# A change to a kernel

A Trainium2 kernel in Tile for eight cores. Each change is traced through the code before it is run; then its result is given, and at the end why.

## The reference

~~~python
import numpy as np
import jax
import jax.numpy as jnp
def _softmax(x, axis=-1):
    return jax.nn.softmax(x, axis=axis)
def _gelu(x):
    return jax.nn.gelu(x, approximate=True)
def _silu(x):
    return jax.nn.silu(x)
def _sigmoid(x):
    return jax.nn.sigmoid(x)
def _layernorm(x, axis=-1, eps=1e-05):
    m = jnp.mean(x, axis=axis, keepdims=True)
    v = jnp.var(x, axis=axis, keepdims=True)
    return (x - m) / jnp.sqrt(v + eps)
def _scatter_add(tgt, idx, src, axis=0):
    return tgt.at[idx].add(src)
def _segment_sum(src, seg, n):
    return jax.ops.segment_sum(src, seg, n)
kernel_name = 'mk_xattn_ffn_d1_seqx_r8_d5d75f'
def setup_float32(seed: int=0):
    np.random.seed(seed)
    _w = jnp.asarray
    def _rec_inputs():
        import jax
        import jax.numpy as jnp
        _rk = jax.random.key(0)
        x = -0.0002928 + 1 * jax.random.normal(jax.random.fold_in(_rk, 1), (8, 56, 128), jnp.float32)
        _lenS = 56 - jax.random.randint(jax.random.fold_in(_rk, 7), (8,), 0, max(1, 56 // 4) + 1, jnp.int32)
        _lenS2 = 1500 - jax.random.randint(jax.random.fold_in(_rk, 8), (8,), 0, max(1, 1500 // 4) + 1, jnp.int32)
        _ctx_1024P = jax.random.normal(jax.random.fold_in(_rk, 11), (8, 16, 128), jnp.float32)
        _ctx_1024c = jax.random.dirichlet(jax.random.fold_in(_rk, 511), 0.3 * jnp.ones((16,), jnp.float32), (8, 1500))
        _ctx_1024t = jnp.einsum('bsk,bkd->bsd', _ctx_1024c, _ctx_1024P)
        _ctx_1024t = _ctx_1024t * jax.lax.rsqrt(jnp.mean(jnp.square(_ctx_1024t)) + 1e-12) * 0.953939
        ctx_1024 = -1.39393e-06 + 0.999914 * (_ctx_1024t + 0.3 * jax.random.normal(jax.random.fold_in(_rk, 611), (8, 1500, 128), jnp.float32))
        return (x, ctx_1024)
    x, ctx_1024 = _rec_inputs()
    def _L0_xattn_setup():
        import jax, jax.numpy as jnp
        import numpy as np
        HEADS = 16
        DIM_HEAD = 64
        QUERY_DIM = 128
        INNER = HEADS * DIM_HEAD
        SCALE = DIM_HEAD ** (-0.5)
        key = jax.random.key(0)
        ks = jax.random.split(key, 6)
        B, N, M = (2, 256, 256)
        x = jax.random.normal(ks[0], (B, N, QUERY_DIM), dtype=jnp.float32)
        context = jax.random.normal(ks[1], (B, M, QUERY_DIM), dtype=jnp.float32)
        s = QUERY_DIM ** (-0.5)
        Wq = jax.random.normal(ks[2], (QUERY_DIM, INNER), dtype=jnp.float32) * s
        Wk = jax.random.normal(ks[3], (QUERY_DIM, INNER), dtype=jnp.float32) * s
        Wv = jax.random.normal(ks[4], (QUERY_DIM, INNER), dtype=jnp.float32) * s
        Wo = jax.random.normal(ks[5], (INNER, QUERY_DIM), dtype=jnp.float32) * INNER ** (-0.5)
        return {'x': x, 'context': context, 'Wq': Wq, 'Wk': Wk, 'Wv': Wv, 'Wo': Wo}
    _L0_xattn_all = _L0_xattn_setup()
    _L0_xattn_in = {k: v for k, v in _L0_xattn_all.items() if k in ('Wq', 'Wk', 'Wv', 'Wo')}
    del _L0_xattn_all
    def _L0_ffn_setup():
        import jax, jax.numpy as jnp
        import numpy as np
        T, Z, D_DIM = (8, 256, 128)
        N_EXP, P_SLOT, H = (64, 32, 128)
        LN_EPS = 1e-05
        key = jax.random.key(0)
        k = jax.random.split(key, 5)
        s = 0.02
        return {'x': jax.random.normal(k[0], (T, Z, D_DIM), dtype=jnp.float32), 'phi_w': jax.random.normal(k[1], (N_EXP * P_SLOT, D_DIM), dtype=jnp.float32) * s, 'phi_b': jax.random.normal(k[2], (N_EXP * P_SLOT,), dtype=jnp.float32) * s, 'expert_w': jax.random.normal(k[3], (N_EXP, D_DIM, H), dtype=jnp.float32) * s, 'expert_b': jax.random.normal(k[4], (N_EXP, H), dtype=jnp.float32) * s}
    _L0_ffn_all = _L0_ffn_setup()
    _L0_ffn_in = {k: v for k, v in _L0_ffn_all.items() if k in ('phi_w', 'phi_b', 'expert_w', 'expert_b')}
    del _L0_ffn_all
    return {'x': x, 'ctx_1024': ctx_1024, 'L0_xattn_Wq': _L0_xattn_in['Wq'], 'L0_xattn_Wk': _L0_xattn_in['Wk'], 'L0_xattn_Wv': _L0_xattn_in['Wv'], 'L0_xattn_Wo': _L0_xattn_in['Wo'], 'L0_ffn_phi_w': _L0_ffn_in['phi_w'], 'L0_ffn_phi_b': _L0_ffn_in['phi_b'], 'L0_ffn_expert_w': _L0_ffn_in['expert_w'], 'L0_ffn_expert_b': _L0_ffn_in['expert_b']}
def reference_float32(x, ctx_1024, L0_xattn_Wq, L0_xattn_Wk, L0_xattn_Wv, L0_xattn_Wo, L0_ffn_phi_w, L0_ffn_phi_b, L0_ffn_expert_w, L0_ffn_expert_b):
    import jax
    import jax.numpy as jnp
    def _L0_xattn_ref(x, context, Wq, Wk, Wv, Wo):
        import jax, jax.numpy as jnp
        import numpy as np
        HEADS = 16
        DIM_HEAD = 64
        QUERY_DIM = 128
        INNER = HEADS * DIM_HEAD
        SCALE = DIM_HEAD ** (-0.5)
        B, N, _ = x.shape
        M = context.shape[1]
        q = (x @ Wq).reshape(B, N, HEADS, DIM_HEAD)
        k = (context @ Wk).reshape(B, M, HEADS, DIM_HEAD)
        v = (context @ Wv).reshape(B, M, HEADS, DIM_HEAD)
        sim = jnp.einsum('bihd,bjhd->bhij', q, k) * SCALE
        attn = jax.nn.softmax(sim, axis=-1)
        out = jnp.einsum('bhij,bjhd->bihd', attn, v)
        out = out.reshape(B, N, INNER)
        return out @ Wo
    def _L0_ffn_ref(x, phi_w, phi_b, expert_w, expert_b):
        import jax, jax.numpy as jnp
        import numpy as np
        T, Z, D_DIM = (8, 256, 128)
        N_EXP, P_SLOT, H = (64, 32, 128)
        LN_EPS = 1e-05
        t, z, d = x.shape
        n = expert_w.shape[0]
        p = phi_w.shape[0] // n
        logits = (jnp.einsum('tzd,ed->tze', x, phi_w) + phi_b).reshape(t, z, n, p)
        D = jax.nn.softmax(logits, axis=3)
        C = jax.nn.softmax(logits, axis=2)
        X_tilde = jnp.einsum('tznp,tzd->npd', D, x)
        X_tilde = jnp.clip(X_tilde, -33000.0, 65000.0)
        mu = jnp.mean(X_tilde, axis=-1, keepdims=True)
        var = jnp.mean(jnp.square(X_tilde - mu), axis=-1, keepdims=True)
        X_tilde = (X_tilde - mu) * jax.lax.rsqrt(var + LN_EPS)
        X_tilde = jnp.tanh(X_tilde)
        Y_tilde = jnp.einsum('npd,ndH->npH', X_tilde, expert_w) + expert_b[:, None, :]
        Y = jnp.einsum('tznp,npH->tzH', C, Y_tilde)
        return Y
    x = x + _L0_xattn_ref(_layernorm(x, axis=-1), ctx_1024, L0_xattn_Wq, L0_xattn_Wk, L0_xattn_Wv, L0_xattn_Wo)
    x = x + _L0_ffn_ref(_layernorm(x, axis=-1), L0_ffn_phi_w, L0_ffn_phi_b, L0_ffn_expert_w, L0_ffn_expert_b)
    return x
_drawn_inputs = setup_float32
def setup_float32(seed=0):
    import zlib
    import numpy as np
    out = dict(_drawn_inputs(seed))
    spreads = {}
    factors = {'L0_ffn_phi_w': 2.776, 'L0_ffn_phi_b': 29.937}
    for name, (base, spread) in spreads.items():
        noise = np.random.default_rng([zlib.crc32(name.encode()), seed]).standard_normal(out[name].shape)
        drawn = base * np.exp(spread * noise) if base else spread * noise
        out[name] = jnp.asarray(drawn.astype(out[name].dtype))
    for name, factor in factors.items():
        out[name] = (out[name] * factor).astype(out[name].dtype)
    return out
def setup_inputs():
    return {k: jnp.asarray(v).astype(jnp.bfloat16) for k, v in setup_float32(0).items()}
def reference(**inputs):
    out = reference_float32(**{k: v.astype(jnp.float32) for k, v in inputs.items()})
    return jax.tree.map(lambda v: v.astype(jnp.bfloat16), out)
~~~

## The kernel

This version passes the check below.

~~~python
import numpy as np
import ml_dtypes
import concourse.bass as bass
from concourse import mybir
AF = mybir.ActivationFunctionType
ALU = mybir.AluOpType
AX = mybir.AxisListType
F32 = mybir.dt.float32
BF = mybir.dt.bfloat16
ET_ = mybir.EngineType
EIGHT = ("core_a", "core_b", "hbm")
G = [list(range(8))]
SAFE_SUM = 1e18
def input_shard_spec():
    return {
        "x": (EIGHT, None, None),
        "ctx_1024": (EIGHT, None, None),
        "L0_ffn_phi_w": (EIGHT, None),
        "L0_ffn_phi_b": (EIGHT,),
        "L0_ffn_expert_w": (EIGHT, None, None),
        "L0_ffn_expert_b": (EIGHT, None),
    }
def consts_array():
    s = np.arange(128)
    sel = (s[:, None] % 32 == s[None, :] % 32) * 1.0
    exp_of = np.zeros((128, 256))
    for n in range(8):
        exp_of[n, 32 * n:32 * n + 32] = 1.0
    sel_n = (s[:, None] // 32 == np.arange(4)[None, :]) * 1.0
    return np.concatenate([sel, exp_of, sel_n], axis=1).astype(ml_dtypes.bfloat16)
def kernel(tc, ins, outs):
    nc = tc.nc
    V, S, P, T = nc.vector, nc.scalar, nc.gpsimd, nc.tensor
    x_d = ins["x"][0]
    ctx_d = ins["ctx_1024"][0].rearrange("(p a) d -> p a d", p=125)
    wq_d, wk_d, wv_d = ins["L0_xattn_Wq"], ins["L0_xattn_Wk"], ins["L0_xattn_Wv"]
    wo_d = ins["L0_xattn_Wo"].rearrange("(j p) d -> p j d", p=128)
    phi_d = ins["L0_ffn_phi_w"].rearrange("(b p) d -> p b d", p=128)
    ew_d = ins["L0_ffn_expert_w"].rearrange("n d h -> d n h")
    table = nc.inline_tensor(consts_array(), "consts_tab")
    out_d = outs[0].rearrange("a p d -> p a d")
    with tc.sbuf_pool(name="cst", bufs=1) as cst, tc.sbuf_pool(name="wk", bufs=1) as wk, \
            tc.sbuf_pool(name="pp", bufs=6) as ppool, \
            tc.psum_pool(name="ps", bufs=2) as ps:
        def ps_s(dt=F32):
            return ps.tile([128, 2, 512 if dt == F32 else 1024], dt, tag="s", name="ps_s")
        def ps_o(dt=F32):
            return ps.tile([128, 512 if dt == F32 else 1024], dt, tag="o", name="ps_o")
        def ps_m(dt=F32):
            return ps.tile([128, 512 if dt == F32 else 1024], dt, tag="m", name="ps_m")
        def mm(out, lhsT, rhs, start=True, stop=True, **kw):
            return T.matmul(out, lhsT=lhsT, rhs=rhs, start=start, stop=stop, **kw)
        x_sb = cst.tile([56, 128], BF, name="x_sb")
        wq = [cst.tile([128, 512], BF, name=f"wq{h}") for h in range(2)]
        wkk = [cst.tile([128, 512], BF, name=f"wk{h}") for h in range(2)]
        ctx = [cst.tile([125, 4, 128], BF, name=f"ctx{c}") for c in range(3)]
        wv = cst.tile([128, 1024], BF, name="wv")
        wo = cst.tile([128, 8, 128], BF, name="wo")
        phi = cst.tile([128, 2, 128], BF, name="phi")
        ew = cst.tile([128, 8, 128], BF, name="ew")
        eb = cst.tile([8, 128], BF, name="eb")
        phib = cst.tile([1, 256], BF, name="phib")
        phib2 = cst.tile([2, 128], BF, name="phib2")
        con = cst.tile([128, 388], BF, name="con")
        sel, exp_of, sel_n = con[:, 0:128], con[0:8, 128:384], con[:, 384:388]
        ones = cst.tile([128, 448], BF, name="ones")
        epsc = cst.tile([128, 1], F32, name="epsc")
        neghalf = cst.tile([128, 1], F32, name="neghalf")
        chk = cst.tile([128, 8], F32, name="chk")
        halves = cst.tile([128, 192], BF, name="halves")
        ident = cst.tile([128, 128], BF, name="ident")
        ph_mine = cst.tile([128, 258], BF, name="ph_mine")
        ph_all = cst.tile([128, 8, 258], BF, name="ph_all")
        xn_all = cst.tile([128, 8, 56], BF, name="xn_all")
        y0_all = cst.tile([128, 8, 128], BF, name="y0_all")
        y1_all = cst.tile([128, 8, 128], BF, name="y1_all")
        ok_all = cst.tile([128, 8, 1], BF, name="ok_all")
        it = cst.tile([1, 1], mybir.dt.int32, name="it")
        o_all = cst.tile([56, 8, 128], BF, name="o_all")
        wkT = [wk.tile([128, 4, 128], BF, name=f"wkT{h}") for h in range(2)]
        qT = [wk.tile([128, 4, 56], BF, name=f"qT{h}") for h in range(2)]
        identf = cst.tile([56, 56], F32, name="identf")
        qp = [wk.tile([128, 2, 224], BF, name=f"qp{h}") for h in range(2)]
        ctxT = [wk.tile([128, 4, 125], BF, name=f"ctxT{c}") for c in range(3)]
        oT = [wk.tile([128, 448], BF, name=f"oT{h}") for h in range(2)]
        at = [wk.tile([128, 224], BF, name=f"at{h}") for h in range(2)]
        def stats(src, tg):
            st = wk.tile([56, 6], F32, name=f"st_{tg}")
            V.bn_stats(st[:], src)
            mv = wk.tile([56, 2], F32, name=f"mv_{tg}")
            V.bn_aggr(mv[:], st[:])
            return mv
        def rstd_rows(mv, tg, dt=F32):
            ln = wk.tile([56, 1], F32, name=f"ln_{tg}")
            S.activation(ln[:], mv[:, 1:2], AF.Ln, bias=epsc[0:56, :])
            rs = wk.tile([56, 1], dt, name=f"rs_{tg}")
            S.activation(rs[:], ln[:], AF.Exp, scale=-0.5)
            return rs
        def wv_mms(pv, h, s):
            for j in range(4):
                col = (8 * h + 2 * j + s) * 64
                mm(pv[64 * s:64 * s + 64, 56 * j:56 * j + 56], wv[:, col:col + 64], oT[h][:, 224 * s + 56 * j:224 * s + 56 * j + 56])
        def wo_mms(py, h):
            if h == 0:
                mm(py[0:56, 0:128], ident[0:56, 0:56], x_sb[:], True, False)
            for j in range(4):
                mm(py[0:56, 0:128], at[h][:, 56 * j:56 * j + 56], wo[:, 4 * h + j, :], False, h == 1 and j == 3)
        def moe(cc, sems, safe, finish_attention, get_py, check_sums=None):
            tg = "s" if safe else "f"
            def tile(shape, dt, name):
                return wk.tile(shape, dt, name=f"{name}_{tg}")
            def warm(n, cols=448):
                for i in range(0 if safe else n):
                    mm(spare[0][:, 0, 0:cols], ident[:], ones[:, 0:cols])
            def bias_e(b):
                mm(pl[b][0:112, :].rearrange("p (i q n) -> p i q n", i=4, n=4), ones[0:1, 0:112],
                   phib[:, 128 * b:128 * b + 128].rearrange("o (n q) -> o q n", n=4).unsqueeze(1).to_broadcast([1, 4, 32, 4]), True, False)
            spare = [ps_s()]
            pl = [ps_o(), ps_o()]
            finish_attention()
            py = get_py()
            bias_e(0)
            bias_e(1)
            pe = ps_s()
            def bias_c(i):
                mm(pe[:, i, 0:448].rearrange("p (a t) -> p a t", a=8), ident[:],
                   ph_all[:, 4 * i:4 * i + 4, 256:258].unsqueeze(3).to_broadcast([128, 4, 2, 56]), True, False)
            bias_c(0)
            bias_c(1)
            x1 = tile([56, 128], F32, "x1")
            mv = stats(py[0:56, 0:128], "b" + tg)
            rs1 = rstd_rows(mv, "b" + tg, BF)
            S.preload_act_table_set("exp_and_others")
            xc1 = tile([56, 128], BF, "xc1")
            V.tensor_scalar(out=xc1[:], in0=py[0:56, 0:128], scalar1=mv[:, 0:1], scalar2=None, op0=ALU.subtract)
            pt = ps_m(BF)
            T.transpose(pt[:, 0:56], xc1[:], ident[0:56, 0:56])
            mm(spare[0][:, 1, 0:56], rs1[:, 0:1].to_broadcast([56, 128]), ident[0:56, 0:56])
            warm(2)
            xcT = tile([128, 56], BF, "xcT")
            V.tensor_copy(xcT[:], pt[:, 0:56])
            xn_mine = tile([128, 56], BF, "xn_mine")
            V.tensor_tensor(out=xn_mine[:], in0=xcT[:], in1=spare[0][:, 1, 0:56], op=ALU.mult)
            V.tensor_copy(x1[:], py[0:56, 0:128])
            inc = cc.remote_dma_broadcast_einops(xn_all[:], xn_mine[:], remote_sem=sems[0], repeat="R p f -> S p R f")
            cc.wait_inc(sems[0], inc, acquire=[xn_all[:]])
            xf = xn_all[:].rearrange("p r t -> p (r t)")
            if not safe:
                check_sums(0)
                check_sums(1)
            for a in range(16):
                mm(pe[:, a // 8, 56 * (a % 8):56 * (a % 8) + 56], ph_all[:, a // 2, 128 * (a % 2):128 * (a % 2) + 128], xn_mine[:],
                   False, a % 8 == 7)
            CU = tile([128, 16, 56], BF, "CU")
            if safe:
                Lc = tile([128, 16, 56], F32, "Lc")
                V.tensor_copy(Lc[:].rearrange("p (i a) t -> p i (a t)", i=2), pe[:, :, 0:448])
                mxc = tile([128, 56], BF, "mxc")
                V.tensor_reduce(out=mxc[:], in_=Lc[:].rearrange("p a t -> p t a"), axis=AX.X, op=ALU.max)
                pm = ps_m(BF)
                T.transpose(pm[0:56, 0:128], mxc[:], ident[:])
                mg = tile([56, 32], BF, "mg")
                V.tensor_reduce(out=mg[:], in_=pm[0:56, 0:128].rearrange("t (g p) -> t p g", g=4), axis=AX.X, op=ALU.max)
                mg4 = tile([56, 4, 32], BF, "mg4")
                V.tensor_copy(mg4[:], mg[:].unsqueeze(1).to_broadcast([56, 4, 32]))
                pm = ps_m(BF)
                T.transpose(pm[:, 0:56], mg4[:].rearrange("t g p -> t (g p)"), ident[0:56, 0:56])
                V.tensor_tensor(out=Lc[:], in0=Lc[:], in1=pm[:, 0:56].unsqueeze(1).to_broadcast([128, 16, 56]), op=ALU.subtract)
                S.activation(CU[:], Lc[:], AF.Exp)
            else:
                for i in range(2):
                    S.activation(CU[:, 8 * i:8 * i + 8, :].rearrange("p a t -> p (a t)"), pe[:, i, 0:448], AF.Exp)
                sT = ps_s()
                for b in range(2):
                    mm(sT[:, b, 0:448], ident[:], ph_mine[:, 256 + b:257 + b].to_broadcast([128, 448]), True, False)
            E = tile([112, 2, 4, 128], BF, "E")
            ET = tile([128, 2, 448], BF, "ET")
            rD = tile([112, 2, 16], BF, "rD")
            Dw = tile([112, 2, 4, 128], BF, "Dw")
            xtok = tile([112, 4, 128], BF, "xtok")
            def e_mms(b):
                for i in range(4):
                    mm(pl[b][0:112, 128 * i:128 * i + 128], xf[:, 112 * i:112 * i + 112],
                       ph_mine[:, 128 * b:128 * b + 128].rearrange("p (n q) -> p q n", n=4), False, i == 3)
            def x_transposes():
                px = ps_m(BF)
                for i in range(4):
                    T.transpose(px[0:112, 128 * i:128 * i + 128], xf[:, 112 * i:112 * i + 112], ident[:])
                V.tensor_copy(xtok[:], px[0:112, 0:512].rearrange("p (i d) -> p i d", i=4))
            def d_inv(b, src):
                with nc.allow_low_precision(reason="softmax weights feed a bf16 matmul"):
                    V.reciprocal(rD[:, b, :], src)
            def d_mul(b):
                V.tensor_tensor(out=Dw[:, b].rearrange("p i (q n) -> p i q n", n=4), in0=E[:, b].rearrange("p i (q n) -> p i q n", n=4),
                                in1=rD[:, b, :].rearrange("p (i n) -> p i n", n=4).unsqueeze(2).to_broadcast([112, 4, 32, 4]), op=ALU.mult)
            if safe:
                for b in range(2):
                    e_mms(b)
                x_transposes()
                Le = tile([112, 8, 32, 4], F32, "Le")
                for b in range(2):
                    V.tensor_copy(Le[:, 4 * b:4 * b + 4].rearrange("p i q n -> p (i q n)"), pl[b][0:112, :])
                mxe = tile([112, 8, 4], F32, "mxe")
                V.tensor_reduce(out=mxe[:], in_=Le[:].rearrange("p i q n -> p i n q"), axis=AX.X, op=ALU.max)
                V.tensor_tensor(out=Le[:], in0=Le[:], in1=mxe[:].unsqueeze(2).to_broadcast([112, 8, 32, 4]), op=ALU.subtract)
                S.activation(E[:].rearrange("p b i e -> p (b i e)"), Le[:].rearrange("p i q n -> p (i q n)"), AF.Exp)
                Ds = tile([112, 8, 4], F32, "Ds")
                V.tensor_reduce(out=Ds[:], in_=E[:].rearrange("p b i (q n) -> p (b i) n q", n=4), axis=AX.X, op=ALU.add)
            else:
                for b in range(2):
                    mm(sT[:, b, 0:448], ph_mine[:, 128 * b:128 * b + 128], xf, False, True)
                e_mms(0)
                x_transposes()
                e_mms(1)
                for b in range(2):
                    S.activation(ET[:, b, :], sT[:, b, 0:448], AF.Exp)
                    S.activation(E[:, b].rearrange("p i e -> p (i e)"), pl[b][0:112, :], AF.Exp)
                pd = ps_s()
                spare[0] = pd
                def d_sums(b):
                    for i in range(4):
                        mm(pd[0:112, 1, 16 * b + 4 * i:16 * b + 4 * i + 4], ET[:, b, 112 * i:112 * i + 112], sel_n)
                d_sums(0)
                d_sums(1)
            X = [tile([128, 128], F32, f"X{b}") for b in range(2)]
            st = [tile([128, 6], F32, f"stx{b}") for b in range(2)]
            mv = [tile([128, 2], F32, f"mvx{b}") for b in range(2)]
            ve = [tile([128, 1], F32, f"vex{b}") for b in range(2)]
            rsx = [tile([128, 1], F32, f"rsx{b}") for b in range(2)]
            Xc = [tile([128, 128], BF, f"Xc{b}") for b in range(2)]
            Tt = [tile([128, 128], BF, f"Tt{b}") for b in range(2)]
            TT = [tile([128, 128], BF, f"TT{b}") for b in range(2)]
            y_mine = [tile([128, 128], BF, f"ym{b}") for b in range(2)]
            y_all = [y0_all, y1_all]
            rZ = tile([128, 56], F32, "rZ")
            pX = [None, None]
            def x_mms(b):
                pX[b] = ps_o()
                for i in range(4):
                    mm(pX[b][:, 0:128], Dw[:, b, i, :], xtok[:, i, :], i == 0, i == 3)
            def clip(b):
                V.tensor_scalar(out=X[b][:], in0=pX[b][:, 0:128], scalar1=-33000.0, scalar2=65000.0, op0=ALU.max, op1=ALU.min)
            def rs_pow(b):
                V.tensor_scalar(out=ve[b][:], in0=mv[b][:, 1:2], scalar1=1e-5, scalar2=None, op0=ALU.add)
                P.tensor_tensor(out=rsx[b][:], in0=ve[b][:], in1=neghalf[:], op=ALU.pow)
            def center(b):
                V.tensor_scalar(out=Xc[b][:], in0=X[b][:], scalar1=mv[b][:, 0:1], scalar2=None, op0=ALU.subtract)
            for b in range(2):
                d_inv(b, Ds[:, 4 * b:4 * b + 4].rearrange("p i n -> p (i n)") if safe else pd[0:112, 1, 16 * b:16 * b + 16])
                d_mul(b)
                x_mms(b)
                warm(2)
            clip(0)
            V.bn_stats(st[0][:], X[0][:])
            V.bn_aggr(mv[0][:], st[0][:])
            rs_pow(0)
            pY = ps_s()
            for b in range(2):
                mm(pY[:, b, 0:128], exp_of[:, 128 * b:128 * b + 128], eb[:], True, False)
            clip(1)
            center(0)
            pZ = ps_m()
            for a in range(16):
                mm(pZ[:, 0:56], sel, CU[:, a, :], a == 0, a == 15)
            V.bn_stats(st[1][:], X[1][:])
            V.bn_aggr(mv[1][:], st[1][:])
            rs_pow(1)
            center(1)
            warm(1)
            pT = [ps_m(BF), None]
            S.activation(Tt[0][:], Xc[0][:], AF.Tanh, scale=rsx[0][:])
            T.transpose(pT[0][:, 0:128], Tt[0][:], ident[:])
            warm(2)
            V.tensor_copy(TT[0][:], pT[0][:, 0:128])
            V.reciprocal(rZ[:], pZ[:, 0:56])
            def checks():
                ok = tile([128, 8], F32, "ok")
                V.tensor_scalar(out=ok[:, 0:4], in0=chk[:, 0:4], scalar1=SAFE_SUM, scalar2=None, op0=ALU.is_le)
                V.tensor_scalar(out=ok[:, 4:8], in0=chk[:, 4:8], scalar1=1.0 / SAFE_SUM, scalar2=None, op0=ALU.is_ge)
                ok1 = tile([128, 1], BF, "ok1")
                V.tensor_reduce(out=ok1[:], in_=ok[:], axis=AX.X, op=ALU.min)
                return ok1
            def experts(b):
                for n in range(4 * b, 4 * b + 4):
                    mm(pY[32 * (n % 4):32 * (n % 4) + 32, b, 0:128], TT[b][:].rearrange("p (q n) -> p q n", n=4)[:, :, n % 4], ew[:, n, :],
                       False, True, tile_position=(0, 32 * (n % 4)))
                S.activation(y_mine[b][:], pY[:, b, 0:128], AF.Copy)
                inc = cc.remote_dma_broadcast_einops(y_all[b][:], y_mine[b][:], remote_sem=sems[1 + b], repeat="R p f -> S p R f")
                cc.wait_inc(sems[1 + b], inc, acquire=[y_all[b][:]])
            if not safe:
                V.tensor_reduce(out=chk[0:112, 2:3], in_=rD[:].rearrange("p b n -> p (b n)"), axis=AX.X, op=ALU.max)
                V.tensor_reduce(out=chk[0:112, 4:5], in_=rD[:].rearrange("p b n -> p (b n)"), axis=AX.X, op=ALU.min)
                V.tensor_reduce(out=chk[:, 3:4], in_=rZ[:], axis=AX.X, op=ALU.max)
                V.tensor_reduce(out=chk[:, 7:8], in_=rZ[:], axis=AX.X, op=ALU.min)
            S.activation(Tt[1][:], Xc[1][:], AF.Tanh, scale=rsx[1][:])
            experts(0)
            warm(1)
            pT[1] = ps_m(BF)
            T.transpose(pT[1][:, 0:128], Tt[1][:], ident[:])
            V.tensor_copy(TT[1][:], pT[1][:, 0:128])
            if not safe:
                ok1 = checks()
                inc = cc.remote_dma_broadcast_einops(ok_all[:], ok1[:], remote_sem=sems[5], repeat="R p f -> S p R f")
                cc.wait_inc(sems[5], inc, acquire=[ok_all[:]])
            experts(1)
            warm(2)
            CT = tile([128, 16, 56], BF, "CT")
            for b in range(2):
                V.tensor_tensor(out=CT[:, b::2, :], in0=CU[:, b::2, :], in1=rZ[:].unsqueeze(1).to_broadcast([128, 8, 56]), op=ALU.mult)
            pR = ps_m()
            mm(pR[0:56, 0:128], identf[:], x1[:], True, False)
            for b in range(2):
                for r in range(8):
                    mm(pR[0:56, 0:128], CT[:, 2 * r + b, :], y_all[b][:, r, :], False, b == 1 and r == 7)
                if b == 0 and not safe:
                    pok = ps_m()
                    mm(pok[0:1, 0:8], ones[:, 0:1], ok_all[:, :, 0])
                    tot = cst.tile([1, 1], F32, name="tot")
                    V.tensor_reduce(out=tot[:], in_=pok[0:1, 0:8], axis=AX.X, op=ALU.add)
                    V.tensor_scalar(out=it[:], in0=tot[:], scalar1=1023.5, scalar2=None, op0=ALU.is_lt)
            o_mine = tile([56, 128], BF, "o_mine")
            V.tensor_copy(o_mine[:], pR[0:56, 0:128])
            inc = cc.remote_dma_broadcast_einops(o_all[:], o_mine[:], remote_sem=sems[3], repeat="R p f -> S p R f")
            cc.wait_inc(sems[3], inc, acquire=[o_all[:]])
        with tc.manual_schedule(engines={ET_.PE, ET_.Activation, ET_.DVE, ET_.Pool, ET_.SP}):
            D = nc.sync.dma_start
            D(out=x_sb[:], in_=x_d)
            D(out=wkk[0][:], in_=wk_d[:, 0:512])
            D(out=wq[0][:], in_=wq_d[:, 0:512])
            D(out=ctx[0][:], in_=ctx_d[:, 0:4, :])
            D(out=wkk[1][:], in_=wk_d[:, 512:1024])
            D(out=wq[1][:], in_=wq_d[:, 512:1024])
            D(out=ctx[1][:], in_=ctx_d[:, 4:8, :])
            D(out=ctx[2][:], in_=ctx_d[:, 8:12, :])
            D(out=phi[:], in_=phi_d)
            D(out=phib2[:], in_=ins["L0_ffn_phi_b"].rearrange("(b p) -> b p", b=2))
            D(out=wv[:], in_=wv_d[:, :])
            D(out=wo[:], in_=wo_d)
            D(out=con[:], in_=table[:, :])
            D(out=phib[:], in_=ins["L0_ffn_phi_b"][None, :])
            D(out=eb[:], in_=ins["L0_ffn_expert_b"][:, :])
            D(out=ew[:], in_=ew_d)
            S.preload_act_table_set("natural_log_exp_and_others")
            V.memset(ones[:], 1.0)
            V.memset(epsc[:], 1e-5)
            V.memset(halves[:], 0.0)
            V.memset(halves[:, 64:128], 1.0)
            V.memset(neghalf[:], -0.5)
            V.memset(chk[:], 1.0)
            P.memset(ident[:], 1.0)
            P.affine_select(out=ident[:], in_=ident[:], compare_op=ALU.is_equal, fill=0.0, base=0, pattern=[[-1, 128]], channel_multiplier=1)
            P.tensor_copy(identf[:], ident[0:56, 0:56])
            junk = ps_s()
            def warm(n, cols=448):
                for i in range(n):
                    mm(junk[:, 0, 0:cols], ones[:, 0:128], ones[:, 0:cols])
            warm(5)
            warm(1, 128)
            mv = stats(x_sb[:], "a")
            c0 = wk.tile([56, 128], BF, name="c0")
            rs = rstd_rows(mv, "a")
            xc0 = wk.tile([56, 128], BF, name="xc0")
            V.tensor_scalar(out=xc0[:], in0=x_sb[:], scalar1=mv[:, 0:1], scalar2=None, op0=ALU.subtract)
            V.tensor_scalar(out=c0[:], in0=xc0[:], scalar1=rs[:], scalar2=None, op0=ALU.mult)
            with tc.collective(replica_groups=G, shared_outs=[xn_all[:], ph_all[:], y0_all[:], y1_all[:], o_all[:], ok_all[:]], sems=6) as cc:
                cT = wk.tile([128, 56], BF, name="cT")
                def wk_tr(h, j, dst, k):
                    T.transpose(dst[:, 128 * k:128 * k + 128], wkk[h][:, 128 * j:128 * j + 128], ident[:])
                def wk_evac(eng, h, lo, hi, src):
                    s_ = src[:, 0:128 * (hi - lo)].rearrange("p (j d) -> p j d", j=hi - lo)
                    if eng is S:
                        S.activation(wkT[h][:, lo:hi, :], s_, AF.Copy)
                    else:
                        V.tensor_copy(wkT[h][:, lo:hi, :], s_)
                def q_mms(h, pq):
                    for j in range(4):
                        mm(pq[:, 56 * j:56 * j + 56], wq[h][:, 128 * j:128 * j + 128], cT[:])
                def q_evac(eng, h, lo, hi, pq):
                    s_ = pq[:, 56 * lo:56 * hi].rearrange("p (j t) -> p j t", j=hi - lo)
                    if eng is S:
                        S.activation(qT[h][:, lo:hi, :], s_, AF.Copy, scale=0.125)
                    else:
                        V.tensor_scalar(out=qT[h][:, lo:hi, :], in0=s_, scalar1=0.125, scalar2=None, op0=ALU.mult)
                def qp_mms(h, s, dst):
                    for j in range(4):
                        mm(dst[:, 56 * j:56 * j + 56], wkT[h][64 * s:64 * s + 64, j, :], qT[h][64 * s:64 * s + 64, j, :])
                def ctx_transposes(c, dst):
                    for a in range(4):
                        T.transpose(dst[:, 128 * a:128 * a + 125], ctx[c][:, a, :], ident[0:125, 0:125])
                def ctx_evac(eng, c, src):
                    s_ = src[:, 0:512].rearrange("p (a k) -> p a k", a=4)[:, :, 0:125]
                    if eng is S:
                        S.activation(ctxT[c][:], s_, AF.Copy)
                    else:
                        V.tensor_copy(ctxT[c][:], s_)
                pk0 = ps_m(BF)
                for j in range(4):
                    wk_tr(0, j, pk0, j)
                warm(2, 128)
                pt = ps_o(BF)
                T.transpose(pt[:, 0:56], c0[:], ident[0:56, 0:56])
                V.tensor_copy(cT[:], pt[:, 0:56])
                warm(1, 256)
                wk_evac(S, 0, 0, 4, pk0)
                pc = ps_s(BF)
                pqa, pqb = ps_o(), ps_o()
                for j in range(4):
                    dst = pqa if j < 2 else pqb
                    mm(dst[:, 56 * (j % 2):56 * (j % 2) + 56], wq[0][:, 128 * j:128 * j + 128], cT[:])
                V.tensor_scalar(out=qT[0][:, 0:2, :], in0=pqa[:, 0:112].rearrange("p (j t) -> p j t", j=2), scalar1=0.125, scalar2=None, op0=ALU.mult)
                S.activation(qT[0][:, 2:4, :], pqb[:, 0:112].rearrange("p (j t) -> p j t", j=2), AF.Copy, scale=0.125)
                ctx_transposes(0, pc[:, 0, :])
                ctx_evac(V, 0, pc[:, 0, :])
                pqp = [ps_o(), ps_o()]
                qp_mms(0, 0, pqp[0])
                qp_mms(0, 1, pqp[1])
                S.activation(qp[0][:, 0, :], pqp[0][:, 0:224], AF.Copy)
                V.tensor_copy(qp[0][:, 1, :], pqp[1][:, 0:224])
                pk1 = ps_m(BF)
                for j in range(4):
                    wk_tr(1, j, pk1, j)
                wk_evac(S, 1, 0, 4, pk1)
                pc1 = ps_m(BF)
                ctx_transposes(1, pc1)
                ctx_evac(V, 1, pc1)
                NG = 12
                pst, pex, po, acc, rS, pv, pS = {}, {}, {}, {}, {}, {}, {}
                def st_mms(g):
                    h, q = divmod(g, 6)
                    pst[g] = ps_s()
                    for b in range(2):
                        a = 2 * q + b
                        mm(pst[g][0:125, b, 0:448], ctxT[a // 4][:, a % 4, :], qp[h][:].rearrange("p s r -> p (s r)"))
                def exps(g):
                    pex[g] = ppool.tile([125, 2, 448], BF, tag="p", name="p")
                    if g == NG - 1:
                        for s in range(2):
                            S.activation(pex[g][:, :, 224 * s:224 * s + 224], pst[g][0:125, :, 224 * s:224 * s + 224], AF.Exp)
                    elif g == 0:
                        for b in range(2):
                            S.activation(pex[g][:, b, :], pst[g][0:125, b, 0:448], AF.Exp)
                    else:
                        S.activation(pex[g][:], pst[g][0:125, :, 0:448], AF.Exp)
                def pv_mms(g):
                    h, q = divmod(g, 6)
                    if q == 0:
                        po[h] = [ps_o()] if h == 0 else [ps_o(), ps_o()]
                    n = 448 // len(po[h])
                    for s, dst in enumerate(po[h]):
                        for b in range(2):
                            a = 2 * q + b
                            mm(dst[:, 0:n], ctx[a // 4][:, a % 4, :], pex[g][:, b, n * s:n * s + n], start=(a == 0), stop=(a == 11))
                def fold(h, dst, src):
                    V.tensor_tensor(out=dst[:], in0=src[:, 0, :], in1=src[:, 1, :], op=ALU.add)
                def add_up(g):
                    h, q = divmod(g, 6)
                    if q == 1:
                        acc[h] = wk.tile([125, 2, 448], BF, name=f"acc{h}")
                        V.tensor_tensor(out=acc[h][:], in0=pex[g - 1][:], in1=pex[g][:], op=ALU.add)
                    elif q > 1 and g < NG - 2:
                        V.tensor_tensor(out=acc[h][:], in0=acc[h][:], in1=pex[g][:], op=ALU.add)
                    if g in (5, 9):
                        a2 = wk.tile([125, 448], BF, name=f"accs{h}")
                        fold(h, a2, acc[h])
                        acc[h] = a2
                    if g == 10:
                        t = wk.tile([125, 448], BF, name="fold10")
                        fold(h, t, pex[g])
                        acc[2] = t
                    if g == 11:
                        acc[3] = wk.tile([125, 448], BF, name="fold11")
                        for s in range(2):
                            c = slice(224 * s, 224 * s + 224)
                            V.tensor_tensor(out=acc[3][:, c], in0=pex[g][:, 0, c], in1=pex[g][:, 1, c], op=ALU.add)
                def sum_mm(h, s, src, first, last):
                    mm(pS[h][:, 0:224], halves[0:125, 64 - 64 * s:192 - 64 * s], src[:, 224 * s:224 * s + 224], start=first, stop=last)
                def ln_sums(h):
                    lnS = wk.tile([128, 224], F32, name=f"lnS{h}")
                    S.activation(lnS[:], pS[h][:, 0:224], AF.Ln)
                    rS[h] = lnS
                def inv_sums(h):
                    r = wk.tile([128, 224], F32, name=f"rS{h}")
                    S.activation(r[:], rS[h][:], AF.Exp, scale=-1.0)
                    rS[h] = r
                def at_evac(h, lo=0, hi=224):
                    V.tensor_tensor(out=at[h][:, lo:hi], in0=pv[h][:, lo:hi], in1=rS[h][:, lo:hi], op=ALU.mult)
                def check_sums(h):
                    V.tensor_reduce(out=chk[:, h:h + 1], in_=rS[h][:], axis=AX.X, op=ALU.max)
                    V.tensor_reduce(out=chk[:, 5 + h:6 + h], in_=rS[h][:], axis=AX.X, op=ALU.min)
                st_mms(0)
                st_mms(1)
                pq1 = ps_m()
                q_mms(1, pq1)
                q_evac(V, 1, 0, 4, pq1)
                pp2 = ps_o(BF)
                for b in range(2):
                    T.transpose(pp2[:, 128 * b:128 * b + 128], phi[:, b, :], ident[:])
                T.transpose(pp2[:, 256:258], phib2[:], ident[0:2, 0:2])
                pc2 = ps_m(BF)
                ctx_transposes(2, pc2)
                V.tensor_copy(ph_mine[:], pp2[:, 0:258])
                ctx_evac(V, 2, pc2)
                inc = cc.remote_dma_broadcast_einops(ph_all[:], ph_mine[:], remote_sem=cc.sems[4], repeat="R p f -> S p R f")
                cc.wait_inc(cc.sems[4], inc, acquire=[ph_all[:]])
                pqp1 = [ps_m(), ps_o()]
                qp_mms(1, 0, pqp1[0])
                qp_mms(1, 1, pqp1[1])
                for s in range(2):
                    V.tensor_copy(qp[1][:, s, :], pqp1[s][:, 0:224])
                for g in range(NG):
                    exps(g)
                    if g + 2 < NG:
                        st_mms(g + 2)
                    if g < NG - 1:
                        pv_mms(g)
                    if g != 5:
                        add_up(g)
                    if g == 5:
                        V.tensor_copy(oT[0][:], po[0][0][:, 0:448])
                        add_up(g)
                    if g == 7:
                        pS[0] = ps_m()
                        for s in range(2):
                            sum_mm(0, s, acc[0], s == 0, s == 1)
                    if g == 10:
                        pS[1] = ps_m()
                        pv[1] = ps_s()[:, 0, :]
                g = NG - 1
                for s in range(2):
                    sum_mm(1, s, acc[1], s == 0, False)
                ln_sums(0)
                inv_sums(0)
                for s in range(2):
                    for b in range(2):
                        a = 10 + b
                        mm(po[1][s][:, 0:224], ctx[a // 4][:, a % 4, :], pex[g][:, b, 224 * s:224 * s + 224], start=False, stop=(a == 11))
                    V.tensor_copy(oT[1][:, 224 * s:224 * s + 224], po[1][s][:, 0:224])
                    if s == 0:
                        for s2 in range(2):
                            sum_mm(1, s2, acc[2], False, False)
                for s in range(2):
                    sum_mm(1, s, acc[3], False, s == 1)
                ln_sums(1)
                rS1 = wk.tile([128, 224], F32, name="rS1")
                for lo in (0, 112):
                    S.activation(rS1[:, lo:lo + 112], rS[1][:, lo:lo + 112], AF.Exp, scale=-1.0)
                rS[1] = rS1
                pv[0] = ps_m()
                wv_mms(pv[0], 0, 0)
                wv_mms(pv[0], 0, 1)
                at_evac(0)
                wv_mms(pv[1], 1, 0)
                wv_mms(pv[1], 1, 1)
                py = ps_m()
                wo_mms(py, 0)
                def finish_attention():
                    at_evac(1, 0, 112)
                    at_evac(1, 112, 224)
                    wo_mms(py, 1)
                moe(cc, cc.sems, False, finish_attention, lambda: py, check_sums)
            D(out=out_d, in_=o_all[:])
        bad = nc.values_load(it[0:1, 0:1], min_val=0, max_val=1)
        with tc.If(bad > 0, preferred_fallthrough_block=False):
            for h in range(2):
                qf = qp[h][:].rearrange("p s r -> p (s r)")
                for k in range(4):
                    sa, sb = ps_s(), ps_o()
                    parts = [sa[0:112, 0, 0:500], sa[0:112, 1, 0:500], sb[0:112, 0:500]]
                    mx = wk.tile([112, 3], F32, name=f"mx{h}{k}")
                    for c in range(3):
                        mm(parts[c], qf[:, 112 * k:112 * k + 112], ctxT[c][:].rearrange("p a k -> p (a k)"))
                        V.tensor_reduce(out=mx[:, c:c + 1], in_=parts[c], axis=AX.X, op=ALU.max)
                    nm = wk.tile([112, 1], F32, name=f"nm{h}{k}")
                    V.tensor_reduce(out=nm[:], in_=mx[:], axis=AX.X, op=ALU.max)
                    V.tensor_scalar(out=nm[:], in0=nm[:], scalar1=-1.0, scalar2=None, op0=ALU.mult)
                    pe = wk.tile([112, 3, 500], F32, name="pexp")
                    for c in range(3):
                        S.activation(pe[:, c, :], parts[c], AF.Exp, bias=nm[:])
                    sm = wk.tile([112, 1], F32, name=f"sm{h}{k}")
                    V.tensor_reduce(out=sm[:], in_=pe[:].rearrange("p c k -> p (c k)"), axis=AX.X, op=ALU.add)
                    V.reciprocal(sm[:], sm[:])
                    pb = wk.tile([112, 12, 125], BF, name="pexpb")
                    V.tensor_scalar(out=pb[:].rearrange("p a k -> p (a k)"), in0=pe[:].rearrange("p c k -> p (c k)"), scalar1=sm[:], scalar2=None, op0=ALU.mult)
                    pacc = ps_o()
                    for a in range(12):
                        pt = ps_m(BF)
                        T.transpose(pt[0:125, 0:112], pb[:, a, :], ident[0:112, 0:112])
                        pTs = ppool.tile([125, 112], BF, tag="pt", name="pTs")
                        V.tensor_copy(pTs[:], pt[0:125, 0:112])
                        mm(pacc[:, 0:112], ctx[a // 4][:, a % 4, :], pTs[:], a == 0, a == 11)
                    V.tensor_copy(oT[h][:, 112 * k:112 * k + 112], pacc[:, 0:112])
                pvs = ps_m()
                for s in range(2):
                    wv_mms(pvs, h, s)
                V.tensor_copy(at[h][:], pvs[:, 0:224])
            pys = ps_m()
            for h in range(2):
                wo_mms(pys, h)
            with tc.collective(replica_groups=G, shared_outs=[xn_all[:], y0_all[:], y1_all[:], o_all[:]], sems=4) as cc:
                moe(cc, cc.sems, True, lambda: None, lambda: pys)
            nc.sync.dma_start(out=out_d, in_=o_all[:])
~~~

## The check

Each version is built for the chip and then run in the instruction-level simulator with its race detector on. The run must end, and the outputs must be finite and agree with the reference within bounds. A version can fail by a data race, a semaphore race, a deadlock, NaN or inf, wrong values, a read of memory that it has not written, or a refusal by the build. The simulator fills memory that was never written with NaN and refuses most reads of bytes that still belong to an earlier tile. Tile gives a tile its slot at its first write; tiles of one tag take their slots in the order in which the code first writes them, while other ready work may be reordered; a deadlock over slots is found when the kernel is built.

## Change 1, to the kernel above

~~~diff
--- before.py
+++ after.py
@@ -58,11 +58,11 @@
         wo = cst.tile([128, 8, 128], BF, name="wo")
         phi = cst.tile([128, 2, 128], BF, name="phi")
         ew = cst.tile([128, 8, 128], BF, name="ew")
-        eb = cst.tile([8, 128], BF, name="eb")
-        phib = cst.tile([1, 256], BF, name="phib")
+        eb = cst.tile([128, 128], BF, name="eb")
+        phib = cst.tile([128, 256], BF, name="phib")
         phib2 = cst.tile([2, 128], BF, name="phib2")
         con = cst.tile([128, 388], BF, name="con")
-        sel, exp_of, sel_n = con[:, 0:128], con[0:8, 128:384], con[:, 384:388]
+        sel, exp_of, sel_n = con[:, 0:128], con[:, 128:384], con[:, 384:388]
         ones = cst.tile([128, 448], BF, name="ones")
         epsc = cst.tile([128, 1], F32, name="epsc")
         neghalf = cst.tile([128, 1], F32, name="neghalf")
@@ -113,8 +113,8 @@
                 for i in range(0 if safe else n):
                     mm(spare[0][:, 0, 0:cols], ident[:], ones[:, 0:cols])
             def bias_e(b):
-                mm(pl[b][0:112, :].rearrange("p (i q n) -> p i q n", i=4, n=4), ones[0:1, 0:112],
-                   phib[:, 128 * b:128 * b + 128].rearrange("o (n q) -> o q n", n=4).unsqueeze(1).to_broadcast([1, 4, 32, 4]), True, False)
+                mm(pl[b][0:112, :].rearrange("p (i q n) -> p i q n", i=4, n=4), ident[:, 0:1].to_broadcast([128, 112]),
+                   phib[:, 128 * b:128 * b + 128].rearrange("o (n q) -> o q n", n=4).unsqueeze(1).to_broadcast([128, 4, 32, 4]), True, False)
             spare = [ps_s()]
             pl = [ps_o(), ps_o()]
             finish_attention()
@@ -136,7 +136,6 @@
             pt = ps_m(BF)
             T.transpose(pt[:, 0:56], xc1[:], ident[0:56, 0:56])
             mm(spare[0][:, 1, 0:56], rs1[:, 0:1].to_broadcast([56, 128]), ident[0:56, 0:56])
-            warm(2)
             xcT = tile([128, 56], BF, "xcT")
             V.tensor_copy(xcT[:], pt[:, 0:56])
             xn_mine = tile([128, 56], BF, "xn_mine")
@@ -216,12 +215,10 @@
                     S.activation(ET[:, b, :], sT[:, b, 0:448], AF.Exp)
                     S.activation(E[:, b].rearrange("p i e -> p (i e)"), pl[b][0:112, :], AF.Exp)
                 pd = ps_s()
-                spare[0] = pd
+                spare[0] = ps_s()
                 def d_sums(b):
                     for i in range(4):
                         mm(pd[0:112, 1, 16 * b + 4 * i:16 * b + 4 * i + 4], ET[:, b, 112 * i:112 * i + 112], sel_n)
-                d_sums(0)
-                d_sums(1)
             X = [tile([128, 128], F32, f"X{b}") for b in range(2)]
             st = [tile([128, 6], F32, f"stx{b}") for b in range(2)]
             mv = [tile([128, 2], F32, f"mvx{b}") for b in range(2)]
@@ -246,11 +243,14 @@
             def center(b):
                 V.tensor_scalar(out=Xc[b][:], in0=X[b][:], scalar1=mv[b][:, 0:1], scalar2=None, op0=ALU.subtract)
             for b in range(2):
+                if not safe:
+                    d_sums(b)
                 d_inv(b, Ds[:, 4 * b:4 * b + 4].rearrange("p i n -> p (i n)") if safe else pd[0:112, 1, 16 * b:16 * b + 16])
+                if b == 1:
+                    clip(0)
                 d_mul(b)
                 x_mms(b)
                 warm(2)
-            clip(0)
             V.bn_stats(st[0][:], X[0][:])
             V.bn_aggr(mv[0][:], st[0][:])
             rs_pow(0)
@@ -337,8 +337,8 @@
             D(out=wv[:], in_=wv_d[:, :])
             D(out=wo[:], in_=wo_d)
             D(out=con[:], in_=table[:, :])
-            D(out=phib[:], in_=ins["L0_ffn_phi_b"][None, :])
-            D(out=eb[:], in_=ins["L0_ffn_expert_b"][:, :])
+            D(out=phib[0:1, :], in_=ins["L0_ffn_phi_b"][None, :])
+            D(out=eb[0:8, :], in_=ins["L0_ffn_expert_b"][:, :])
             D(out=ew[:], in_=ew_d)
             S.preload_act_table_set("natural_log_exp_and_others")
             V.memset(ones[:], 1.0)
@@ -350,6 +350,8 @@
             P.memset(ident[:], 1.0)
             P.affine_select(out=ident[:], in_=ident[:], compare_op=ALU.is_equal, fill=0.0, base=0, pattern=[[-1, 128]], channel_multiplier=1)
             P.tensor_copy(identf[:], ident[0:56, 0:56])
+            P.memset(phib[:], 0.0)
+            P.memset(eb[:], 0.0)
             junk = ps_s()
             def warm(n, cols=448):
                 for i in range(n):
~~~

### Trace

1. The hunks in order.
 - Tiles: `eb` grows from 8 to 128 partitions and `phib` from 1 to 128; `exp_of` becomes all 128 rows of `con` columns 128:384.
 - `bias_e`: contraction over 128 rows, stationary `ident[:, 0:1].to_broadcast([128, 112])`, moving `phib` on 128 rows; writes the banks of `pl[b]`, tag "o".
 - One `warm(2)` goes, on the first `spare[0]` (tag "s").
 - `spare[0] = ps_s()` adds one tile of tag "s"; the two `d_sums` calls leave this place.
 - `d_sums(b)` enters the loop over b; `clip(0)` moves between `d_inv(1)` and `d_mul(1)`.
 - The two bias DMAs now write `phib[0:1, :]` and `eb[0:8, :]`.
 - `P.memset(phib[:], 0.0)` and `P.memset(eb[:], 0.0)` are added after the identity is built.

2. Shapes of the tiles and of `exp_of`. `phib` holds 512 bytes per partition and `eb` 256, as before; only partitions are added, so space does not grow. `consts_array` fills `exp_of[n, ...]` for n in 0..7 and leaves rows 8 to 127 zero, and `con` is loaded whole. The product `exp_of[:, 128*b:...]` with `eb[:]` is 128 by 128 on both sides. Rows 8 and up contribute zero times whatever `eb` holds, so those bytes must be finite, which makes the memset necessary.

3. `bias_e`. Column 0 of `ident` is 1 at partition 0 and 0 elsewhere, by the `affine_select` with `is_equal`. Broadcast to 112 columns it makes every output row the sum of `phib` row 0 and 127 zero products. The operands are 128x112 and 128x(4,32,4), 512 output columns, one bank. A zero-step stationary operand is also used by the `rs1[:, 0:1].to_broadcast` matmul, which is unchanged. The operand is legal and the algebra is right provided row 0 of `phib` holds the bias.

4. Removed `warm(2)`. It wrote bank 0 of the first spare tile, which no line reads; `xn_mine` reads bank 1, written by the `rs1` matmul. No data wait leaves with it.

5. Can the extra "s" tile run out of slots? There are two slots of two banks each, beside two "o" and two "m": 8 banks. First-write order in the fast pass is spare, `pe`, `sT`, `pd`, new spare, `pY`. `sT` takes spare's slot once `xn_mine` has been formed. `pd` takes `pe`'s slot after the `CU` exponentials. The new spare is first written by `warm(2)` of trip b=0 and takes `sT`'s slot after the `ET` exponentials. It lives until the last `warm(2)` after `experts(1)`. `pY` therefore needs `pd`'s slot, whose last reader is `d_inv(1)`. On the TensorE queue the order is `d_sums(0)`, `x_mms(0)`, warm, `d_sums(1)`, `x_mms(1)`, warm, `pY`. On VectorE it is `d_inv(0)`, `d_mul(0)`, `d_inv(1)`, `clip(0)`, `d_mul(1)`. Nothing before `d_inv(1)` needs `pY`, so the slot frees and there is no cycle.

6. Does `d_sums(1)` collide with `d_inv(0)` in bank 1 of `pd`? Both touch that bank, in columns 16..31 and 0..15. The tile dependencies serialise a same-bank pair of two engines, so TensorE waits for the reciprocal. The Trainium skill, PSUM page, says a `first_mm` matmul clears bits and not data; each of these groups is a single matmul, so nothing is lost.

7. `clip(0)`. It reads `pX[0]`, written by `x_mms(0)` in trip 0, and writes `X[0]`, which `V.bn_stats(st[0][:], X[0][:])` reads after the loop. In trip 1 `pX[0]` is still held, with two "o" slots for `pX[0]` and `pX[1]` after `pl` is consumed by the `E` exponentials. The move holds up, in the safe pass too.

8. The memsets against the DMAs. The code writes `D(out=phib[0:1, :], ...)` and `D(out=eb[0:8, :], ...)` first; `P.memset(phib[:], 0.0)` and `P.memset(eb[:], 0.0)` stand about a dozen lines later and cover all 128 partitions, rows 0 and 0..7 included. Is the order the other way at run time? Dependencies follow program order, so here the later write to the overlapping bytes waits for the earlier one: the Pool memset waits on the DMA and then overwrites it. It is ordered, hence no race, but both tiles end as all zeros. No later line reloads either. Pool merely stalls for the DMAs, which depend on nothing from Pool, so no hang arises.

9. What do zero `phib` values do? `E` = exp(logit without bias), while `ET` comes from `sT`, seeded by `ph_mine[:, 256 + b...]`, which carries the bias through `phib2`. So `rD` is correct and each slot's row of `X` is scaled by exp(-bias of that slot). The row is then centred and divided by its own deviation, so the factor cancels apart from eps 1e-5 and rounding. In the fast pass this loss is nearly invisible. `rD` and `rZ` are finite and ordinary, so `it` stays 0 and the safe pass is not entered.

10. What do zero `eb` values do? `mm(pY[:, b, 0:128], exp_of..., eb[:], True, False)` now seeds `pY` with zeros instead of `expert_b`, and `experts` adds only `TT` times `ew`. Nothing normalises after that. The missing term in the output is the sum over n of b_n times the sum over p of C. C sums to 1 over 64 experts for each of 32 slots, so the weight is about 0.5 per expert. With b_n of spread 0.02 the term is about 0.5 x 8 x 0.02 = 0.08 per output column, the same sign for nearly all tokens. The output is of order 1, so the error is several percent, well above bf16 rounding near 0.4 percent. The bound of the check is not printed.

11. Weighing. PSUM slots, banks, shapes and the moved `clip(0)` and `d_sums` hold. The certain fault on every schedule is the zeroing of `phib` and `eb` after their loads. Everything remains finite and ordered, so the forecast is finite output lacking `expert_b`. The residual doubt is only whether the bounds are loose enough to accept about 0.08.

Verdict before the run: it gives wrong values (chance of passing: 7 in 100).

### Result

The version gave wrong values.

~~~text
AssertionError: relative error 6.854925e-02 > 2e-2
assert 0.06854924994815731 < 0.02
~~~

## Trying a fix

Steps 8 and 10 found it: the late `P.memset` of `phib` and `eb` erases the loaded biases, and the missing `expert_b` term fits the relative error 6.854925e-02 against the bound 2e-2. The zeros must come before both DMAs; the padded rows still need them.

~~~diff
--- before.py
+++ after.py
@@ -338,4 +338,6 @@
             D(out=wo[:], in_=wo_d)
             D(out=con[:], in_=table[:, :])
+            P.memset(phib[:], 0.0)
+            P.memset(eb[:], 0.0)
             D(out=phib[0:1, :], in_=ins["L0_ffn_phi_b"][None, :])
             D(out=eb[0:8, :], in_=ins["L0_ffn_expert_b"][:, :])
@@ -351,6 +353,4 @@
             P.affine_select(out=ident[:], in_=ident[:], compare_op=ALU.is_equal, fill=0.0, base=0, pattern=[[-1, 128]], channel_multiplier=1)
             P.tensor_copy(identf[:], ident[0:56, 0:56])
-            P.memset(phib[:], 0.0)
-            P.memset(eb[:], 0.0)
             junk = ps_s()
             def warm(n, cols=448):
~~~

Each DMA now waits for its memset, so `phib` row 0 and `eb` rows 0 to 7 keep the loaded values and the padded rows are zero. The memsets wait for nothing, so the new wait of the sync queue on Pool closes no cycle. No tile or space is added. The doubt left is a second fault in the moved `d_sums` or the extra spare tile that the value error hid. Chance of passing: 94 in 100.

The patched version passed the check.

The pass bears out that rows 0 to 7 of `eb` survive to their readers. It says little of row 0 of `phib`, since by step 9 its loss is nearly invisible in the output; that row's survival follows from the order of the lines. The version was not run on a chip, and the shares of the two tiles were not run apart. The patch cures the fault and keeps the whole change, so the moved `d_sums` and the added spare tile passed with it. Both loads, and the `ew` load queued behind them, now come after two Pool memsets.

## Why change 1 failed

Of two plain writes to the same bytes, neither of them by TensorE, the one later in program order stays: Tile's dependency tracking makes it wait for the earlier one and guards nothing of its content. Before the change each load covered its whole tile and no memset touched either, so nothing could erase a bias. A chip would lose the biases too, since the semaphores enforce this same order.

The trace in hindsight. The forecast of wrong values was right, and step 8 decided it. Step 10's 0.08 per column was an absolute estimate, of the same order as the reported relative error.

Step 5 contains a false order. It lists the first writes as spare, `pe`, `sT`, but `bias_c(0)` writes `pe` before the `rs1` matmul first writes the spare tile, so the order is `pe`, spare, `sT`, `pd`, new spare, `pY`. Its bank count, 4 + 2 + 2 = 8, is right, and its conclusion stands: nothing before `d_inv(1)` needs `pY`, and the version was built and ran to its end.

Step 11's doubt, whether the bounds would accept the loss, is settled: the bound is 2e-2. The trace named no second fault and the patched version showed none. It keeps the added `spare[0] = ps_s()`, the moved `clip(0)` and the wider operands, so its pass agrees with steps 2, 3 and 7 and with the conclusion of step 5.

To carry over. When a change widens a tile and adds a memset for the padding, check that a memset which also covers the loaded rows stands before the load in program order; Tile will faithfully order a later full-tile memset after the load and erase it.
